# Edge-attention scores, softmax and normalised node updates of a graph layer

A Trainium2 kernel in raw Bass, and a series of changes to it. Each change is traced through the code, then its result is given.

The tensor engine first multiplies node chunks from `xa` by folded weights. One product goes through `pq_sb` to `pq_dram`, and the other is split over the scalar, vector and Pool engines into the three parts of `pk`. The edge loop then runs over pairs of 512-edge groups: the tensor engine sums edge, one-hot and gathered-row terms in `pre`, while the scalar and vector engines apply the sloped activation and reduce head scores into `score`. The Pool engine gathers source rows into the `rows` ring, the sync queue loads edges and indices, and node blocks are interleaved into the same loop. A softmax over all scores and a final loop over `left` follow, and counting semaphores order every buffer between the queues.

## The inputs

The reference program's inputs, by name, type and shape:

~~~text
x: float32 [12500, 128]
src: int32 [412500]
dst: int32 [412500]
edge_attr_64: float32 [412500, 64]
L0_gnn_Wn: float32 [128, 128]
L0_gnn_bn: float32 [128]
L0_gnn_Wq: float32 [128, 128]
L0_gnn_bq: float32 [128]
L0_gnn_Wk: float32 [128, 128]
L0_gnn_bk: float32 [128]
L0_gnn_Wv: float32 [128, 128]
L0_gnn_bv: float32 [128]
L0_gnn_We: float32 [64, 128]
L0_gnn_be: float32 [128]
L0_gnn_A1: float32 [384, 128]
L0_gnn_b1: float32 [128]
L0_gnn_A2: float32 [128, 8]
L0_gnn_b2: float32 [8]
L0_gnn_gamma: float32 [128]
L0_gnn_beta: float32 [128]
~~~

## The kernel

This version passes the check below. Parts that the changes do not touch are left out, as marked.

~~~python
from contextlib import ExitStack
import numpy as np
import concourse.bass as bass
from concourse import mybir
F32 = mybir.dt.float32
BF16 = mybir.dt.bfloat16
I32 = mybir.dt.int32
ALU = mybir.AluOpType
ACT = mybir.ActivationFunctionType
AX_X = mybir.AxisListType.X
RED = bass.bass_isa.ReduceOp
P = 128
GROUP = 512
TILES = GROUP // P
PAIR = 2 * GROUP
PT = PAIR // P
CHUNK = 4
WIDE = 3
EXTRA = 1
QUAD = 4
SLOPE = 0.2
EPS = 1e-5
MORE = 256
KEY = 8192.0
OUT_MORE = P
BLOCK_LAG = 3
XA = 3
FIRST_PAIRS = 3
FIRST = 2 * FIRST_PAIRS
TURN_PAIRS = 4
RING = 2 * TURN_PAIRS
SRC_RING = 4
def largest_divisor(n, most):
    return max(d for d in range(1, most + 1) if n % d == 0)
def over_pairs(eng, pairs, blocks, pair_step, node_step):
    for q in range(FIRST_PAIRS):
        pair_step(q, q % 2, q // 2, None, 0)
    total = (pairs - FIRST_PAIRS) // TURN_PAIRS
    assert total * TURN_PAIRS + FIRST_PAIRS == pairs
    halves = TURN_PAIRS // 2
    with_nodes = -(-(blocks + BLOCK_LAG) // halves)
    peel = -(-BLOCK_LAG // halves)
    full = blocks // halves
    assert total > with_nodes + 1 and full > peel
    def iteration(i, nodes):
        for u in range(TURN_PAIRS):
            n = FIRST_PAIRS + u
            pair_step(n + TURN_PAIRS * i, n % 2, n // 2 + halves * i, u, i)
            if nodes:
                node_step(halves * i + u // 2, u % 2)
    for i in range(peel):
        iteration(i, True)
    with eng.Fori(peel, full) as i:
        iteration(i, True)
    for i in range(full, with_nodes):
        iteration(i, True)
    with eng.Fori(with_nodes, total - 1) as i:
        iteration(i, False)
    iteration(total - 1, False)
def wait(eng, sem, value):
    if not isinstance(value, int) or value > 0:
        eng.wait_ge(sem, value)
def build(nc, x_rows, x_blocks, x_chunks, edges, src_first, src_ring, dst_pairs, dst_spans, src_tiles, dst_tiles, wqT, wkT, weT, wv, wn,
          bn, bq, bk, bv, be, A1, b1, A2, b2, gamma, beta, out, n_edges):
    n_pad, D = x_rows.shape
    H = A2.shape[1]
    DE = weT.shape[1]
# ... lines 68 to 72 left out
    CW = CHUNK * P
# ... lines 74 to 81 left out
    pq_dram = nc.dram_tensor("pq_dram", (n_pad, D), F32).ap()
    y_dram = nc.dram_tensor("y_dram", (n_pad + P, D), F32).ap()
    span_dram = nc.dram_tensor("span_dram", (info_parts * info_cols, 2), I32).ap()
    with ExitStack() as ctx:
        def sb(name, shape, dt):
            return ctx.enter_context(nc.sbuf_tensor(name, shape, dt))
        def ps(name, shape, dt):
            return ctx.enter_context(nc.psum_tensor(name, shape, dt))
        def sem(name):
            return ctx.enter_context(nc.semaphore(name))
# ... lines 92 to 116 left out
        spans = sb("spans", [info_parts, 8, info_cols], I32)
        info = sb("info", [1, groups, 4], I32)
        edge = sb("edge", [P, 2, GROUP], F32)
        dst_b = sb("dst_b", [P, 2, PAIR], I32)
        src_0 = sb("src_0", [P, FIRST * TILES], I32)
        src_i = sb("src_i", [P, SRC_RING, RING * TILES], I32)
        rows_0 = sb("rows_0", [P, FIRST, TILES, P], F32)
        rows = sb("rows", [P, RING, TILES, P], F32)
        onehot = sb("onehot", [P, 2, GROUP], BF16)
        extra = sb("extra", [P, EXTRA, GROUP], BF16)
        sloped = sb("sloped", [P, 2, GROUP], F32)
        hidden = sb("hidden", [P, QUAD, GROUP], F32)
        head_s = sb("head_s", [P, GROUP], F32)
        head_l = sb("head_l", [P, GROUP], F32)
        score = sb("score", [P, tiles + 1], F32)
        cols = sb("cols", [P, 16], F32)
        key = sb("key", [P, key_cols], F32)
        flag = sb("flag", [P, key_cols], F32)
        count_i = sb("count_i", [1, 1], I32)
        tile_i = sb("tile_i", [1, 1], I32)
        seg_col = sb("seg_col", [P, 2], I32)
        seg_f = sb("seg_f", [P, 8], F32)
        seg_to = sb("seg_to", [P, 1], I32)
        seg_st = sb("seg_st", [P, 2, 6], F32)
        seg_m = sb("seg_m", [P, 2, 4], F32)
        node_x = sb("node_x", [P, P], F32)
        node_r = sb("node_r", [P, P], F32)
        node_y = sb("node_y", [P, P], F32)
        node_t = sb("node_t", [P, P], F32)
        node_o = sb("node_o", [P, P], F32)
        node_st = sb("node_st", [P, 2, 6], F32)
# ... lines 148 to 186 left out
        s_pk_hi = sem("pk_high_made")
        s_pk_rest = sem("pk_rest_made")
        s_pk_mid = sem("pk_mid_made")
        s_pk_lo = sem("pk_low_made")
        s_first = sem("first_weights_loaded")
        s_bias = sem("biases_loaded")
        s_late = sem("node_weights_loaded")
        s_y_init = sem("rows_behind_y_written")
        s_edge = [sem(f"edges_loaded{i}") for i in range(2)]
        s_dst = [sem(f"dst_loaded{i}") for i in range(2)]
        s_src_0 = sem("first_src_loaded")
        s_src = [sem(f"src_loaded{i}") for i in range(SRC_RING)]
        s_rows_0 = [sem(f"first_rows_gathered{i}") for i in range(FIRST)]
        s_rows = [sem(f"rows_gathered{i}") for i in range(RING)]
        s_added = sem("rows_added")
        s_pq = sem("source_products_copied")
        s_pq_out = [sem(f"source_products_stored{i}") for i in range(WIDE)]
        s_edge_used = sem("edges_used")
        s_onehot = sem("onehot_ready")
        s_onehot_used = sem("onehot_used")
        s_extra = sem("extra_onehots_ready")
        s_extra_used = sem("extra_onehots_used")
        s_sloped = sem("sloped_ready")
        s_hidden = sem("hidden_ready")
        s_heads = sem("heads_ready")
        s_head_s = sem("heads_sloped")
        s_head_l = sem("heads_relued")
        s_head_t = sem("heads_turned")
        s_b2_zero = sem("head_biases_cleared")
        s_wide_a2 = sem("wide_head_weights_made")
        s_score = sem("scores_ready")
        s_soft = sem("softmax_steps")
# ... lines 219 to 254 left out
        EDGE_WEIGHTS, NODE_WEIGHTS = 3 + QUAD, 6
        quads = -(-pairs // 2)
        def quad_of(q, u, i):
            return q // 2 if isinstance(q, int) else (FIRST_PAIRS + u) // 2 + TURN_PAIRS // 2 * i
        def quad_slot(q, u, back):
            return ((q if u is None else FIRST_PAIRS + u) // 2 - back) % 2
        def valid(b):
            return not isinstance(b, int) or 0 <= b < blocks
        def info_of(eng, g, n, most):
            return eng.value_load(info[0:1, bass.ds(g, 1), n:n + 1].rearrange("a b c -> a (b c)"), min_val=0,
                                  max_val=most)
        def word_of(eng, g):
            return info_of(eng, g, 3, 4 * MORE * MORE - 1)
        def window_of(word, n):
            part = word & (2 * MORE - 1) if n == 0 else word >> (2 * MORE).bit_length() - 1
            return (part & (MORE - 1)).with_bounds(min_val=0, max_val=blocks - 1), part >> MORE.bit_length() - 1
        def rounds_of(eng, g):
            return info_of(eng, g, 1, blocks // EXTRA + 1), info_of(eng, g, 2, groups * (blocks // EXTRA + 1))
        def row_of(eng, t, b, s):
            eng.dma_start(t[:, :], b.rearrange("(a n) -> a n", a=1).to_broadcast([P, b.shape[0]])).then_inc(s, 16)
        SPAN_STEPS = 2 * info_cols + 5
        halves = (0, tiles // 2), (tiles // 2, tiles)
        MADE = 7
        block = ctx.enter_context(nc.Block())
        @block.sync
        def _(sp):
            sp.dma_start(w_in[:, 0, :], wqT).then_inc(s_first, 16)
            sp.dma_start(a1_in[:, :, :], A1.rearrange("(c p) n -> p c n", p=P)).then_inc(s_first, 16)
            sp.dma_start(src_0[:, :], src_first).then_inc(s_src_0, 16)
            def src_load(m, slot):
                sp.dma_start(src_i[:, slot, :], src_ring[bass.ds(m, 1), :, :].rearrange("a p n -> (a p) n")).then_inc(
                    s_src[slot], 16)
            def products_out(c):
                sp.wait_ge(s_pq, c + 1)
                sp.dma_start(pq_dram[c * CW:(c + 1) * CW, :].rearrange("(j p) d -> p j d", p=P),
                             pq_sb[:, c % WIDE, :, :]).then_inc(s_pq_out[c % WIDE], 16)
            def table_step(c):
                wait(sp, s_table, c - XA + 1)
                sp.dma_start(xa[:, c % XA, :], x_chunks[c, :, :]).then_inc(s_xa[c % XA], 16)
                if c >= XA:
                    products_out(c - XA)
                if c == 1:
                    sp.dma_start(span_in, dst_spans).then_inc(s_span_in, 16)
                if c == info_cols + 4:
                    sp.wait_ge(s_span, SPAN_STEPS)
                    sp.dma_start(span_dram.rearrange("(p g) c -> p (g c)", p=info_parts),
                                 spans[:, 6:8, :].rearrange("p a b -> p (a b)")).then_inc(s_span_out, 16)
                if c == info_cols + 6:
                    sp.wait_ge(s_span_out, 16)
                    sp.dma_start(span_row, span_dram[0:groups, :].rearrange("(a g) c -> a g c", a=1)).then_inc(
                        s_span_row, 16)
            for c in range(chunks):
                table_step(c)
            for c in range(chunks - XA, chunks):
                products_out(c)
            for m in range(SRC_RING - 1):
                src_load(m, m)
            sp.dma_start(wv_sb[:, :], wv).then_inc(s_late, 16)
            sp.dma_start(wn_sb[:, :], wn).then_inc(s_late, 16)
            for t, b in ((bv_row, bv), (bn_row, bn), (gamma_row, gamma), (beta_row, beta)):
                row_of(sp, t, b, s_late)
            def pair_step(q, slot, turn):
                wait(sp, s_hidden, 2 * q - 3)
                sp.dma_start(dst_b[:, slot, :],
                             dst_pairs[bass.ds(q, 1), :].to_broadcast([P, PAIR])).then_inc(s_dst[slot], 16)
                wait(sp, s_edge_used, q - 1)
                sp.dma_start(edge[:, slot, :], edges[bass.ds(q, 1), :, :].rearrange("a p n -> (a p) n")).then_inc(
                    s_edge[slot], 16)
            def node_step(i, u):
                if u == 1 and valid(i):
                    wait(sp, s_node_h, i)
                    sp.dma_start(node_x[:, :], x_blocks[bass.ds(i, 1), :, :].rearrange("a p n -> (a p) n")).then_inc(
                        s_node_x, 16)
                if u == 1 and valid(i - 1):
                    wait(sp, s_node_t, 4 * (i - 1))
                    sp.dma_start(node_r[:, :],
                                 x_row_blocks[bass.ds(i - 1, 1), :, :].rearrange("a p n -> (a p) n")).then_inc(
                        s_node_r, 16)
                if u == 0 and valid(i - 2):
                    wait(sp, s_node_y, i - 1)
                    sp.dma_start(y_blocks[bass.ds(i - 2, 1), :, :].rearrange("a p n -> (a p) n"),
                                 node_y[:, :]).then_inc(s_node_y_out, 16)
                if u == 0 and valid(i - 3):
                    wait(sp, s_node_o, i - 2)
                    sp.dma_start(out_blocks[bass.ds(i - 3, 1), :, :].rearrange("a p n -> (a p) n"),
                                 node_o[:, :]).then_inc(s_node_out, 16)
            def turn(i, w, nodes):
                for u in range(TURN_PAIRS):
                    n = FIRST_PAIRS + u
                    pair_step(n + TURN_PAIRS * i, n % 2, n // 2 + TURN_PAIRS // 2 * i)
                    if nodes:
                        node_step(TURN_PAIRS // 2 * i + u // 2, u % 2)
                    if u == 2 and (not isinstance(i, int) or i + SRC_RING - 1 < turns):
                        if not isinstance(i, int) or i > 0:
                            sp.wait_ge(s_added, FIRST + RING * i)
                        src_load(i + SRC_RING - 1, (w + SRC_RING - 1) % SRC_RING)
            def four_turns(j, nodes):
                for w in range(SRC_RING):
                    turn(SRC_RING * j + w, w, nodes)
# ... lines 354 to 382 left out
        def _(pool):
# ... lines 384 to 388 left out
            pool.wait_ge(s_const, 3)
            pool.affine_select(out=ident[:, :], in_=ident[:, :], compare_op=ALU.not_equal, fill=1.0, base=0,
                               pattern=[[-1, P]], channel_multiplier=1).then_inc(s_const, 1)
            pool.affine_select(out=before[:, :], in_=ones_f[:, :], compare_op=ALU.is_gt, fill=0.0, base=0,
                               pattern=[[-1, P]], channel_multiplier=1).then_inc(s_const, 1)
            pool.memset(key[:, :], 0.0).then_inc(s_const, 1)
            pool.memset(flag[:, :], 0.0).then_inc(s_const, 1)
            for c in range(chunks):
                pool.wait_ge(s_pk_mid, c + 1)
                pool.tensor_tensor(pk[:, c * CHUNK:(c + 1) * CHUNK, 2, :],
                                   pk_rest[:, c % WIDE, :].rearrange("p (j d) -> p j d", j=CHUNK),
                                   pk[:, c * CHUNK:(c + 1) * CHUNK, 1, :], ALU.subtract).then_inc(s_pk_lo, 1)
            def gather(to, at, s):
                pool.indirect_dma_start(to, None, pq_dram, bass.IndirectOffsetOnAxis(at, 0)).then_inc(s, 16)
            pool.wait_ge(s_src_0, 16)
            for n in range(WIDE):
                pool.wait_ge(s_pq_out[n], 16 * ((chunks - n + WIDE - 1) // WIDE))
            for g in range(FIRST):
                for k in range(TILES):
                    gather(rows_0[:, g, k, :], src_0[:, g * TILES + k:g * TILES + k + 1], s_rows_0[g])
            def turn(i, w, later):
                pool.wait_ge(s_src[w], 16 * (i // SRC_RING + 1) if isinstance(i, int) else later)
                for r in range(RING):
                    if not isinstance(i, int) or i > 0:
                        pool.wait_ge(s_added, FIRST + RING * i + r - RING + 1)
                        pool.sem_inc(s_passed, 1)
                    for k in range(TILES):
                        at = r * TILES + k
                        gather(rows[:, r, k, :], src_i[:, w, at:at + 1], s_rows[r])
            for w in range(SRC_RING):
                turn(w, w, None)
            with pool.Fori(1, turns // SRC_RING) as j:
                for w in range(SRC_RING):
                    turn(SRC_RING * j + w, w, 16 * j + 16)
            pool.wait_ge(s_soft, 2)
            pool.partition_all_reduce(cols[:, 1:2], cols[:, 0:1], P, RED.max).then_inc(s_max, 1)
            pool.wait_ge(s_counts, 4)
            pool.partition_all_reduce(cols[:, 7:8], cols[:, 6:7], P, RED.add).then_inc(s_counts, 1)
            pool.wait_ge(s_left, 1)
            pool.wait_ge(s_y_init, 16)
            pool.wait_ge(s_node_y_out, 16 * blocks)
            pool.wait_ge(s_node_out, 16 * blocks)
# ... lines 431 to 443 left out
                pool.indirect_dma_start(seg_xs[:, :], None, x_rows,
                                        bass.IndirectOffsetOnAxis(seg_col[:, 0:1], 0)).then_inc(s_seg_xs, 16)
                pool.wait_ge(s_seg, 10 * i + 10)
                pool.sem_inc(s_passed, 1)
                pool.indirect_dma_start(y_dram, bass.IndirectOffsetOnAxis(seg_to[:, 0:1], 0), seg_y[:, :],
                                        None).then_inc(s_seg_y_out, 16)
                pool.wait_ge(s_seg_ln, 11 * i + 11)
                pool.sem_inc(s_passed, 1)
                pool.indirect_dma_start(out, bass.IndirectOffsetOnAxis(seg_to[:, 0:1], 0), seg_o[:, :],
                                        None).then_inc(s_seg_out, 16)
                pool.wait_ge(s_seg_y_out, 16 * i + 16)
                pool.wait_ge(s_seg_out, 16 * i + 16)
        @block.scalar
        def _(act):
            act.dma_start(w_in[:, 1, :], wkT).then_inc(s_first, 16)
            for n, b in enumerate((bq, bk, be, b1)):
                act.dma_start(bcols[:, n:n + 1], b.rearrange("(p a) -> p a", a=1)).then_inc(s_bias, 16)
            act.dma_start(we_in[:, 0, 0:DE], weT).then_inc(s_weights, 16)
            act.dma_start(we_in[:, 1, DE:P], weT).then_inc(s_weights, 16)
            act.dma_start(a2_sb[:, :], A2).then_inc(s_weights, 16)
            act.wait_ge(s_b2_zero, 1)
            for j in range(QUAD):
                act.dma_start(b2_cols[32 * j:32 * j + H, 0:1], b2.rearrange("(p a) -> p a", a=1)).then_inc(
                    s_weights, 16)
            def middle(c):
                act.wait_ge(s_pk_rest, c + 1)
                act.copy(pk[:, c * CHUNK:(c + 1) * CHUNK, 1, :],
                         pk_rest[:, c % WIDE, :].rearrange("p (j d) -> p j d", j=CHUNK)).then_inc(s_pk_mid, 1)
            def table_step(c):
                act.wait_ge(s_table, c + 1)
                act.copy(pk[:, c * CHUNK:(c + 1) * CHUNK, 0, :], wide[c % WIDE][:, :, 1, :]).then_inc(s_pk_hi, 1)
                if c > 0:
                    middle(c - 1)
            for c in range(chunks):
                table_step(c)
            middle(chunks - 1)
            act.wait_ge(s_bias_col, 1)
            act.wait_ge(s_late, 16 * NODE_WEIGHTS)
            act.dma_start(y_dram[n_pad:n_pad + P, :], bn_row[:, :]).then_inc(s_y_init, 16)
            def heads_slope(quad, slot):
                act.wait_ge(s_heads, QUAD * quad + QUAD if not isinstance(quad, int) else
                            min(QUAD * quad + QUAD, groups))
                wait(act, s_head_l, quad)
                act.activation(head_s[:, :], heads[slot], ACT.Identity, bias=b2_cols[:, 1:2],
                               scale=SLOPE).then_inc(s_head_s, 1)
            def pair_step(q, slot, turn, u, i):
                for h in range(2):
                    g = 2 * q + h
                    act.wait_ge(s_added, g + 1)
                    wait(act, s_hidden, g - 1)
                    act.activation(sloped[:, h, :], pre[2 * slot + h], ACT.Identity, bias=bias_col[:, 1:2],
                                   scale=SLOPE).then_inc(s_sloped, 1)
                if slot == 0 and (not isinstance(q, int) or q > 0):
                    heads_slope(quad_of(q, u, i) - 1, quad_slot(q, u, 1))
            def node_step(i, u):
                n, b = (1, i - 1) if u == 0 else (0, i)
                if valid(b):
                    act.wait_ge(s_node_m[n], b + 1)
                    act.activation(node_m[:, n, 2:3], node_m[:, n, 1:2], ACT.Sqrt, bias=cols[:, 12:13]).then_inc(
                        s_node_sd[n], 1)
            over_pairs(act, pairs, blocks, pair_step, node_step)
            heads_slope(quads - 1, (quads - 1) % 2)
            act.wait_ge(s_soft, 3)
            for n, (a, b) in enumerate(halves):
                act.activation(score[:, a:b], score[:, a:b], ACT.Exp, bias=cols[:, 2:3], scale=1.0 / H,
                               accum_out=cols[:, 13 + n:14 + n]).then_inc(s_exp, 1)
            act.wait_ge(s_left, 1)
            left = act.value_load(count_i[0:1, 0:1], min_val=1, max_val=tiles)
            with act.Fori(0, left) as i:
                for n in range(2):
                    act.wait_ge(s_seg_ln, 11 * i + (2, 9)[n])
                    act.activation(seg_m[:, n, 2:3], seg_m[:, n, 1:2], ACT.Sqrt, bias=cols[:, 12:13]).then_inc(
                        s_seg_sd, 1)
        @block.tensor
        def _(pe):
# ... lines 519 to 523 left out
            def table_step(c):
                pe.wait_ge(s_xa[c % XA], 16 * (c // XA + 1))
                if c == 0:
                    pe.wait_ge(s_folded, 1)
                wait(pe, s_pk_rest, c - WIDE + 1)
                wait(pe, s_pq, c - WIDE + 1)
                for j in range(CHUNK):
                    last = pe.matmul(wide[c % WIDE][:, j, :, :].rearrange("p t d -> p (t d)"),
                                     xa[:, c % XA, j * P:(j + 1) * P],
                                     w_fold[:, 0:2, :].rearrange("p t d -> p (t d)"), start=True, stop=True)
                last.then_inc(s_table, 1)
                if c == info_cols:
                    pe.wait_ge(s_bias, 64)
                    for n in range(3):
                        pe.matmul(bias_ps, a1_in[:, n, :], bcols[:, n:n + 1], start=(n == 0), stop=(n == 2))
                    pe.wait_ge(s_weights, 16 * EDGE_WEIGHTS)
                    pe.wait_ge(s_cast, 2)
                    pe.matmul(fold[:, 2, :], we_in[:, 0, :], a1_in[:, 2, :], start=True, stop=True)
                    pe.matmul(fold[:, 3, :], we_in[:, 1, :], a1_in[:, 2, :], start=True, stop=True).then_inc(s_fold, 1)
            for c in range(chunks):
                table_step(c)
            pe.wait_ge(s_pk_lo, chunks)
            pe.wait_ge(s_pk_mid, chunks)
            pe.wait_ge(s_pk_hi, chunks)
            pe.wait_ge(s_const, MADE)
            pe.wait_ge(s_pq, chunks)
            pe.wait_ge(s_wide_a2, 2 + QUAD)
            pe.wait_ge(s_folded, 3)
            pe.wait_ge(s_info, 8)
            pe.sem_inc(s_extra_used, 1)
            flat = pk[:, :, :, :].rearrange("p b c n -> p (b c n)")
            def score_mm(g, j, quad, slot, last=False):
                pe.wait_ge(s_hidden, g + 1)
                if j == 0:
                    wait(pe, s_head_l, quad - 1)
                pe.matmul(heads[slot], a2_wide[:, j, :], hidden[:, j, :], start=(j == 0), stop=(j == QUAD - 1 or last),
                          skip_group_check=True).then_inc(s_heads, 1)
            def heads_turn(quad):
                pe.wait_ge(s_head_l, quad + 1)
                wait(pe, s_score, quad)
                for k in range(TILES):
                    last = pe.transpose(turned[:, k * P:(k + 1) * P], head_l[:, k * P:(k + 1) * P], ident[:, :])
                last.then_inc(s_head_t, 1)
            def add_rows(q, h, slot, u, i):
                g = 2 * q + h
                if isinstance(q, int) and q < FIRST_PAIRS:
                    pe.wait_ge(s_rows_0[g], 64)
                    four = [rows_0[:, g, k, :] for k in range(TILES)]
                else:
                    pe.wait_ge(s_rows[2 * u + h], 64 * (i + 1))
                    four = [rows[:, 2 * u + h, k, :] for k in range(TILES)]
                for k in range(TILES):
                    last = pe.matmul(pre[2 * slot + h][:, k * P:(k + 1) * P], four[k], ident[:, :], is_transpose=True,
                                     start=False, stop=(k == TILES - 1), skip_group_check=True)
                last.then_inc(s_added, 1)
            def pair_step(q, slot, turn, u, i):
                for h in range(2):
                    g = 2 * q + h
                    to = pre[2 * slot + h]
                    if h == 0:
                        pe.wait_ge(s_edge[slot], 16 * (turn + 1))
                    wait(pe, s_hidden, g - QUAD + 1)
                    product = pe.matmul(to, w_fold[:, 2 + h, :], edge[:, slot, :], start=True, stop=False,
                                        skip_group_check=True)
                    if h == 1:
                        product.then_inc(s_edge_used, 1)
                    else:
                        word = word_of(pe, g)
                    first, more = window_of(word, h)
                    pe.wait_ge(s_onehot, g + 1)
                    for c in range(3):
                        last = pe.matmul(to, flat[:, bass.ds(first * (3 * P) + c * P, P)], onehot[:, h, :],
                                         start=False, stop=False, skip_group_check=True)
                    last.then_inc(s_onehot_used, 1)
                    with pe.If(more > 0):
                        n_extra, n_before = rounds_of(pe, g)
                        with pe.Fori(0, n_extra) as r:
                            pe.wait_ge(s_extra, n_before + r + 1)
                            done = (first + r * EXTRA).with_bounds(min_val=0, max_val=blocks - 1)
                            for w in range(EXTRA):
                                for c in range(3):
                                    at = done * (3 * P) + (1 + w) * 3 * P + c * P
                                    last = pe.matmul(to, flat[:, bass.ds(at, P)], extra[:, w, :],
                                                     start=False, stop=False, skip_group_check=True)
                            last.then_inc(s_extra_used, 1)
                    add_rows(q, h, slot, u, i)
                    if h == 1:
                        score_mm(2 * q, 2 * slot, quad_of(q, u, i), quad_slot(q, u, 0))
                        if slot == 1 and (not isinstance(q, int) or q > 1):
                            heads_turn(quad_of(q, u, i) - 1)
                    elif not isinstance(q, int) or q > 0:
                        back = 1 - slot
                        score_mm(2 * q - 1, 2 * (1 - slot) + 1, quad_of(q, u, i) - back, quad_slot(q, u, back))
            def node_step(i, u):
                if u == 0 and valid(i):
                    if isinstance(i, int) and i == 0:
                        pe.wait_ge(s_late, 16 * NODE_WEIGHTS)
                    pe.wait_ge(s_node_x, 16 * (i + 1))
                    wait(pe, s_node_y, i)
                    pe.matmul(node_ps[:, 0:P], node_x[:, :], wn_sb[:, :], start=True, stop=True).then_inc(s_node_h, 1)
            over_pairs(pe, pairs, blocks, pair_step, node_step)
            score_mm(groups - 1, (groups - 1) % QUAD, quads - 1, (quads - 1) % 2, True)
# ... lines 626 to 631 left out
            for c in range(key_cols):
                last = pe.matmul(pre[1][0:key_parts, c:c + 1], nonzero[:, c * key_parts:(c + 1) * key_parts],
                                 ones_b[:, :], start=True, stop=True)
            last.then_inc(s_counts, 1)
            pe.wait_ge(s_left, 1)
            left = pe.value_load(count_i[0:1, 0:1], min_val=1, max_val=tiles)
            with pe.Fori(0, left) as i:
                pe.wait_ge(s_seg_x, 16 * i + 16)
                pe.wait_ge(s_seg, 10 * i + 3)
                pe.matmul(pre[0][:, 0:P], seg_x[:, :], seg_w[:, :], start=True, stop=True).then_inc(s_seg_mm, 1)
                pe.wait_ge(s_seg, 10 * i + 4)
                pe.matmul(pre[0][:, P:2 * P], seg_t[:, :], wv_sb[:, :], start=True, stop=False)
                pe.matmul(pre[0][:, P:2 * P], seg_w[:, :], bv_row[:, :], start=False, stop=True).then_inc(s_seg_mm, 1)
        @block.vector
        def _(dve):
            dve.memset(b2_cols[:, :], 0.0).then_inc(s_b2_zero, 1)
            dve.memset(a2_wide[:, :, :], 0.0).then_inc(s_wide_a2, 1)
            dve.memset(we_in[:, 0, DE:P], 0.0).then_inc(s_cast, 1)
            dve.memset(we_in[:, 1, 0:DE], 0.0).then_inc(s_cast, 1)
            dve.wait_ge(s_iota, 2)
            dve.tensor_copy(iota_f[:, :], iota_i[:, :]).then_inc(s_cast, 1)
            dve.memset(cols[:, 12:13], EPS).then_inc(s_cast, 1)
            dve.memset(zeros_f, 0.0).then_inc(s_zeros, 1)
            dve.wait_ge(s_fold, 1)
            fold = fold_ps.rearrange("p (c n) -> p c n", c=4)
            dve.tensor_copy(w_fold[:, 0:2, :], fold[:, 0:2, :]).then_inc(s_folded, 1)
            sv = span_in.rearrange("p (g n) -> p g n", g=info_cols)
            def table_step(c):
                dve.wait_ge(s_pk_hi, c + 1)
                wait(dve, s_pk_lo, c - WIDE + 1)
                dve.tensor_tensor(pk_rest[:, c % WIDE, :].rearrange("p (j d) -> p j d", j=CHUNK),
                                  wide[c % WIDE][:, :, 1, :],
                                  pk[:, c * CHUNK:(c + 1) * CHUNK, 0, :], ALU.subtract).then_inc(s_pk_rest, 1)
                wait(dve, s_pq_out[c % WIDE], 16 * (c // WIDE))
                dve.tensor_copy(pq_sb[:, c % WIDE, :, :], wide[c % WIDE][:, :, 0, :]).then_inc(s_pq, 1)
                if c < info_cols:
                    if c == 0:
                        dve.wait_ge(s_span_in, 16)
                    for n, op in enumerate((ALU.min, ALU.max)):
                        dve.tensor_reduce(spans[:, n, c:c + 1], sv[:, c, :], AX_X, op).then_inc(s_span, 1)
                if c == info_cols:
                    spans_done()
                if c >= chunks - len(INFO_STEPS):
                    INFO_STEPS[c - chunks + len(INFO_STEPS)]()
            def spans_done():
                dve.wait_ge(s_fold, 2)
                dve.tensor_copy(w_fold[:, 2:4, :], fold[:, 2:4, :]).then_inc(s_folded, 1)
                dve.tensor_tensor(bias_col[:, 0:1], bias_ps, bcols[:, 3:4], ALU.add).then_inc(s_folded, 1)
                dve.wait_ge(s_weights, 16 * EDGE_WEIGHTS)
                dve.wait_ge(s_wide_a2, 1)
                for j in range(QUAD):
                    dve.tensor_copy(a2_wide[:, j, 32 * j:32 * j + H], a2_sb[:, :]).then_inc(s_wide_a2, 1)
                dve.tensor_scalar(b2_cols[:, 1:2], b2_cols[:, 0:1], SLOPE, None, ALU.mult).then_inc(s_wide_a2, 1)
                at = 2 * info_cols
                dve.wait_ge(s_span, at)
# ... lines 687 to 690 left out
                dve.wait_ge(s_span, at + 1)
                dve.tensor_tensor(spans[:, 4, :], spans[:, 3, :], spans[:, 2, :], ALU.subtract).then_inc(s_span, 1)
                dve.wait_ge(s_span, at + 2)
                scale = (1 << 16) // EXTRA + (EXTRA > 1)
# ... lines 695 to 700 left out
            def rounds():
                dve.wait_ge(s_span_row, 16)
                dve.tensor_copy(rounds_f, span_row[:, :, 1]).then_inc(s_info, 1)
                dve.wait_ge(s_info, 1)
                dve.wait_ge(s_zeros, 1)
                dve.tensor_tensor_scan(sums_f, rounds_f, zeros_f, 0.0, ALU.add, ALU.add).then_inc(
                    s_info, 1)
            def rounds_before():
                dve.wait_ge(s_info, 2)
                dve.tensor_copy(info[:, :, 0:2], span_row[:, :, :]).then_inc(s_info, 1)
                dve.tensor_tensor(info[:, :, 2], sums_f, rounds_f, ALU.subtract).then_inc(s_info, 1)
            def words():
                dve.wait_ge(s_info, 4)
                dve.tensor_scalar(rounds_f, rounds_f, 1.0, float(MORE), ALU.min, ALU.mult).then_inc(
                    s_info, 1)
                dve.wait_ge(s_info, 5)
                dve.tensor_tensor(sums_f, rounds_f, info[:, :, 0], ALU.add).then_inc(s_info, 1)
            def double_words():
                dve.wait_ge(s_info, 6)
                dve.scalar_tensor_tensor(out=info[:, 0:groups - 1, 3], in0=sums_f[:, 1:groups], scalar=2.0 * MORE,
                                         in1=sums_f[:, 0:groups - 1], op0=ALU.mult, op1=ALU.add).then_inc(s_info, 1)
                dve.tensor_copy(info[:, groups - 1:groups, 3], sums_f[:, groups - 1:groups]).then_inc(s_info, 1)
            INFO_STEPS = rounds, rounds_before, words, double_words
            for c in range(chunks):
                table_step(c)
            dve.memset(pk[:, blocks:blocks + EXTRA, :, :], 0.0).then_inc(s_cast, 1)
            if n_edges % P:
                dve.tensor_scalar(cols[:, 4:5], iota_f[:, 0:1], float(n_edges % P), -0.5, ALU.is_lt,
# ... lines 729 to 734 left out
            def windows(q, slot, turn, h, word, part):
# ... lines 736 to 738 left out
                    if h == 0:
                        dve.wait_ge(s_dst[slot], 16 * (turn + 1))
                    wait(dve, s_onehot_used, g - 1)
                    dve.tensor_scalar(onehot[:, h, :], dst, iota_f[:, bass.ds(first, 1)], None,
                                      ALU.is_equal).then_inc(s_onehot, 1)
# ... lines 744 to 753 left out
            def relu(g, h, j):
                dve.wait_ge(s_sloped, g + 1)
                wait(dve, s_heads, g - QUAD + 1)
                dve.scalar_tensor_tensor(out=hidden[:, j, :], in0=pre[j], scalar=bias_col[:, 0:1],
                                         in1=sloped[:, h, :], op0=ALU.add, op1=ALU.max).then_inc(s_hidden, 1)
            def heads_relu(quad, slot):
                dve.wait_ge(s_head_s, quad + 1)
                wait(dve, s_head_t, quad)
                dve.scalar_tensor_tensor(out=head_l[:, :], in0=heads[slot], scalar=b2_cols[:, 0:1], in1=head_s[:, :],
                                         op0=ALU.add, op1=ALU.max).then_inc(s_head_l, 1)
            def scores(quad, of=QUAD):
                dve.wait_ge(s_head_t, quad + 1)
                by_head = turned.rearrange("p (k j r) -> p j k r", k=TILES, j=QUAD)
                dve.tensor_reduce(score[:, bass.ds(quad * (QUAD * TILES), of * TILES)].rearrange(
                    "p (j k) -> p j k", k=TILES), by_head[:, 0:of, :, 0:H], AX_X, ALU.add).then_inc(s_score, 1)
            def pair_step(q, slot, turn, u, i):
                word = word_of(dve, 2 * q + 1)
                if not isinstance(q, int) or q > 0:
                    relu(2 * q - 1, 1, 2 * (1 - slot) + 1)
                if slot == 1 and (not isinstance(q, int) or q > 1):
                    heads_relu(quad_of(q, u, i) - 1, quad_slot(q, u, 1))
                if slot == 0 and (not isinstance(q, int) or q > 2):
                    scores(quad_of(q, u, i) - 2)
                windows(q, slot, turn, 1, word, 0)
                relu(2 * q, 0, 2 * slot)
                if not isinstance(q, int) or q < pairs - 1:
                    windows(q + 1, 1 - slot, turn + slot, 0, word, 1)
            def moments(n, b, rows_of, waited):
                waited()
                dve.bn_stats(node_st[:, n, :], rows_of[:, :]).then_inc(s_node_st[n], 1)
                dve.wait_ge(s_node_st[n], b + 1)
                dve.sem_inc(s_passed, 1)
                dve.bn_aggr(node_m[:, n, 0:2], node_st[:, n, :]).then_inc(s_node_m[n], 1)
            def inverse(n, b):
                dve.wait_ge(s_node_sd[n], b + 1)
                dve.reciprocal(node_m[:, n, 3:4], node_m[:, n, 2:3]).then_inc(s_node_inv[n], 1)
                dve.wait_ge(s_node_inv[n], b + 1)
            def node_step(i, u):
                if u == 0 and valid(i - 1):
                    b = i - 1
                    inverse(0, b)
                    wait(dve, s_node_o, b)
                    dve.tensor_scalar(node_t[:, :], node_y[:, :], node_m[:, 0, 0:1], node_m[:, 0, 3:4], ALU.subtract,
                                      ALU.mult).then_inc(s_node_t, 1)
                    dve.wait_ge(s_node_t, 4 * b + 1)
                    dve.tensor_tensor(node_t[:, :], node_t[:, :], gamma_row[:, :], ALU.mult).then_inc(s_node_t, 1)
                    dve.wait_ge(s_node_t, 4 * b + 2)
                    dve.tensor_tensor(node_t[:, :], node_t[:, :], beta_row[:, :], ALU.add).then_inc(s_node_t, 1)
                    dve.wait_ge(s_node_t, 4 * b + 3)
                    dve.wait_ge(s_node_r, 16 * (b + 1))
                    dve.tensor_tensor(node_t[:, :], node_t[:, :], node_r[:, :], ALU.add).then_inc(s_node_t, 1)
                    moments(1, b, node_t, lambda: dve.wait_ge(s_node_t, 4 * b + 4))
                if u == 1 and valid(i - 1):
                    b = i - 1
                    inverse(1, b)
                    wait(dve, s_node_out, 16 * b)
                    dve.tensor_scalar(node_o[:, :], node_t[:, :], node_m[:, 1, 0:1], node_m[:, 1, 3:4], ALU.subtract,
                                      ALU.mult).then_inc(s_node_o, 1)
                if u == 1 and valid(i):
                    if isinstance(i, int) and i == 0:
                        dve.wait_ge(s_late, 16 * NODE_WEIGHTS)
                    dve.wait_ge(s_node_h, i + 1)
                    wait(dve, s_node_y_out, 16 * i)
                    dve.tensor_tensor(node_y[:, :], node_ps[:, 0:P], bn_row[:, :], ALU.add).then_inc(s_node_y, 1)
                    moments(0, i, node_y, lambda: dve.wait_ge(s_node_y, i + 1))
            windows(0, 0, 0, 0, word_of(dve, 0), 0)
# ... lines 820 to 858 left out
            dve.tensor_reduce(cols[:, 6:7], flag[:, :], AX_X, ALU.add).then_inc(s_counts, 1)
            dve.tensor_scalar(key[0:kp, :], key[0:kp, :], iota_f[0:kp, 0:1], None, ALU.subtract).then_inc(s_seg_key, 1)
            dve.wait_ge(s_seg_key, 1)
            dve.tensor_tensor(key[:, :], key[:, :], flag[:, :], ALU.mult).then_inc(s_seg_key, 1)
# ... lines 863 to 867 left out
            with dve.Fori(0, left) as i:
# ... lines 869 to 889 left out
                dve.tensor_reduce(seg_f[:, 2:3], seg_s[:, :], AX_X, ALU.max).then_inc(s_seg, 1)
                dve.tensor_tensor(seg_f[:, 3:4], iota_f[:, 0:1], seg_f[:, 1:2], ALU.subtract).then_inc(s_seg, 1)
                dve.wait_ge(s_seg, 10 * i + 7)
                dve.tensor_scalar(seg_f[:, 4:5], seg_f[:, 3:4], float(n_pad), seg_f[:, 2:3], ALU.add,
# ... lines 894 to 900 left out
                for n, v in enumerate((seg_y, seg_x)):
# ... lines 902 to 909 left out
                    dve.tensor_scalar((seg_x if n == 0 else seg_o)[:, :], v[:, :], seg_m[:, n, 0:1], seg_m[:, n, 3:4],
                                      ALU.subtract, ALU.mult).then_inc(s_seg_ln, 1)
                    if n == 0:
                        dve.wait_ge(s_seg_ln, at + 4)
# ... lines 914 to 922 left out
_ROWS = ("x_rows", "x_blocks", "x_chunks", "edges", "src_first", "src_ring", "dst_pairs", "dst_spans", "src_tiles", "dst_tiles", "wqT", "wkT",
# ... lines 924 to 952 left out
def kernel(**inputs):
    import concourse.bacc as bacc
    from concourse.bass_utils import run_bass_kernel_spmd
    n, d = inputs["x"].shape
    arrays = {f"in_{k}_dram": a for k, a in lay_out(**inputs).items()}
    nc = bacc.Bacc("TRN2", target_bir_lowering=False, num_devices=1)
    args = [nc.dram_tensor(k, a.shape, mybir.dt.from_np(a.dtype), kind="ExternalInput").ap() for k, a in arrays.items()]
    rows = arrays["in_x_rows_dram"].shape[0] + OUT_MORE
    out = nc.dram_tensor("out_0_dram", (rows, d), F32, kind="ExternalOutput").ap()
    build(nc, *args, out, inputs["edge_attr_64"].shape[0])
    r = run_bass_kernel_spmd(nc, [arrays], core_ids=[0])
    return r.results[0]["out_0_dram"][:n]
~~~

## The check

Each version is built for the chip and then run in the instruction-level simulator with its race detector on. The run must end, and the outputs must be finite and agree with the reference within bounds. A version can fail by a data race (a PSUM bank conflict among them), a semaphore race, a deadlock, NaN or inf, wrong values, a read of memory that it has not written, or a refusal by the build. The simulator fills memory that was never written with NaN and refuses most reads of bytes that still belong to an earlier tile.

## Change 1, to the kernel above

~~~diff
--- before.py
+++ after.py
@@ -30,6 +30,7 @@
 TURN_PAIRS = 4
 RING = 2 * TURN_PAIRS
 SRC_RING = 4
+PACE = 1024
 def largest_divisor(n, most):
     return max(d for d in range(1, most + 1) if n % d == 0)
 def over_pairs(eng, pairs, blocks, pair_step, node_step):
@@ -129,6 +130,7 @@
         head_s = sb("head_s", [P, GROUP], F32)
         head_l = sb("head_l", [P, GROUP], F32)
         score = sb("score", [P, tiles + 1], F32)
+        pace = sb("pace", [P, PACE], F32)
         cols = sb("cols", [P, 16], F32)
         key = sb("key", [P, key_cols], F32)
         flag = sb("flag", [P, key_cols], F32)
@@ -199,6 +201,7 @@
         s_rows_0 = [sem(f"first_rows_gathered{i}") for i in range(FIRST)]
         s_rows = [sem(f"rows_gathered{i}") for i in range(RING)]
         s_added = sem("rows_added")
+        s_pace = sem("pool_paused")
         s_pq = sem("source_products_copied")
         s_pq_out = [sem(f"source_products_stored{i}") for i in range(WIDE)]
         s_edge_used = sem("edges_used")
@@ -295,6 +298,23 @@
                     products_out(c - XA)
                 if c == 1:
                     sp.dma_start(span_in, dst_spans).then_inc(s_span_in, 16)
+                if c == 2:
+                    for m in range(SRC_RING - 1):
+                        src_load(m, m)
+                    for n, b in enumerate((bq, bk, be, b1)):
+                        sp.dma_start(bcols[:, n:n + 1], b.rearrange("(p a) -> p a", a=1)).then_inc(s_bias, 16)
+                    sp.dma_start(we_in[:, 0, 0:DE], weT).then_inc(s_weights, 16)
+                    sp.dma_start(we_in[:, 1, DE:P], weT).then_inc(s_weights, 16)
+                    sp.dma_start(a2_sb[:, :], A2).then_inc(s_weights, 16)
+                    sp.wait_ge(s_b2_zero, 1)
+                    for j in range(QUAD):
+                        sp.dma_start(b2_cols[32 * j:32 * j + H, 0:1], b2.rearrange("(p a) -> p a", a=1)).then_inc(
+                            s_weights, 16)
+                if c == 3:
+                    sp.dma_start(wv_sb[:, :], wv).then_inc(s_late, 16)
+                    sp.dma_start(wn_sb[:, :], wn).then_inc(s_late, 16)
+                    for t, b in ((bv_row, bv), (bn_row, bn), (gamma_row, gamma), (beta_row, beta)):
+                        row_of(sp, t, b, s_late)
                 if c == info_cols + 4:
                     sp.wait_ge(s_span, SPAN_STEPS)
                     sp.dma_start(span_dram.rearrange("(p g) c -> p (g c)", p=info_parts),
@@ -307,12 +327,6 @@
                 table_step(c)
             for c in range(chunks - XA, chunks):
                 products_out(c)
-            for m in range(SRC_RING - 1):
-                src_load(m, m)
-            sp.dma_start(wv_sb[:, :], wv).then_inc(s_late, 16)
-            sp.dma_start(wn_sb[:, :], wn).then_inc(s_late, 16)
-            for t, b in ((bv_row, bv), (bn_row, bn), (gamma_row, gamma), (beta_row, beta)):
-                row_of(sp, t, b, s_late)
             def pair_step(q, slot, turn):
                 wait(sp, s_hidden, 2 * q - 3)
                 sp.dma_start(dst_b[:, slot, :],
@@ -456,15 +470,6 @@
         @block.scalar
         def _(act):
             act.dma_start(w_in[:, 1, :], wkT).then_inc(s_first, 16)
-            for n, b in enumerate((bq, bk, be, b1)):
-                act.dma_start(bcols[:, n:n + 1], b.rearrange("(p a) -> p a", a=1)).then_inc(s_bias, 16)
-            act.dma_start(we_in[:, 0, 0:DE], weT).then_inc(s_weights, 16)
-            act.dma_start(we_in[:, 1, DE:P], weT).then_inc(s_weights, 16)
-            act.dma_start(a2_sb[:, :], A2).then_inc(s_weights, 16)
-            act.wait_ge(s_b2_zero, 1)
-            for j in range(QUAD):
-                act.dma_start(b2_cols[32 * j:32 * j + H, 0:1], b2.rearrange("(p a) -> p a", a=1)).then_inc(
-                    s_weights, 16)
             def middle(c):
                 act.wait_ge(s_pk_rest, c + 1)
                 act.copy(pk[:, c * CHUNK:(c + 1) * CHUNK, 1, :],
@@ -644,13 +649,13 @@
                 pe.matmul(pre[0][:, P:2 * P], seg_w[:, :], bv_row[:, :], start=False, stop=True).then_inc(s_seg_mm, 1)
         @block.vector
         def _(dve):
-            dve.memset(b2_cols[:, :], 0.0).then_inc(s_b2_zero, 1)
-            dve.memset(a2_wide[:, :, :], 0.0).then_inc(s_wide_a2, 1)
             dve.memset(we_in[:, 0, DE:P], 0.0).then_inc(s_cast, 1)
             dve.memset(we_in[:, 1, 0:DE], 0.0).then_inc(s_cast, 1)
             dve.wait_ge(s_iota, 2)
             dve.tensor_copy(iota_f[:, :], iota_i[:, :]).then_inc(s_cast, 1)
             dve.memset(cols[:, 12:13], EPS).then_inc(s_cast, 1)
+            dve.memset(a2_wide[:, :, :], 0.0).then_inc(s_wide_a2, 1)
+            dve.memset(b2_cols[:, :], 0.0).then_inc(s_b2_zero, 1)
             dve.memset(zeros_f, 0.0).then_inc(s_zeros, 1)
             dve.wait_ge(s_fold, 1)
             fold = fold_ps.rearrange("p (c n) -> p c n", c=4)
~~~

The change moves the bias, edge-weight, node-weight and first `src_i` loads into early table steps of the sync queue, moves the `a2_wide` and `b2_cols` memsets later, and declares `pace` and `s_pace`. Two things are to be checked: whether `s_b2_zero` is reached without anything the sync queue issues after waiting on it, and whether every early-loaded buffer is free of other use when its load lands.

`s_b2_zero` gets its one increment from the `b2_cols` memset, and the only wait ahead of it on the vector queue is `dve.wait_ge(s_iota, 2)`. That same wait already precedes the `w_fold` copy, which gives `s_folded` 1, which `table_step(0)` on the tensor engine needs for `s_table` 1, which sync step 3 awaits. Sync steps 0 to 2 have `c - XA + 1` at -2, -1 and 0, so they wait for nothing before `sp.wait_ge(s_b2_zero, 1)`. No circle forms.

The four `b2` loads follow the sole `b2_cols` memset. The `we_in` loads fill columns `0:DE` and `DE:P` of its two halves, and the memsets fill the others. Counts match: four bias loads give 64, seven edge-weight loads give 112, six late loads give 96. `src_i` slots 0 to 2 get one load each, read behind `pool.wait_ge(s_src[w], ...)` at 16 and reloaded behind `s_added`. `s_wide_a2` ends at 1 + 4 + 1 = 6, the awaited `2 + QUAD`. No printed line uses the other loaded buffers before their loads, and their readers come behind these counts, so each load lands in a free buffer and before its readers.

Verdict: it passes the check.

Result: the version passed the check.

## Change 2, on top of change 1

~~~diff
--- before.py
+++ after.py
@@ -203,7 +203,7 @@
         s_added = sem("rows_added")
         s_pace = sem("pool_paused")
         s_pq = sem("source_products_copied")
-        s_pq_out = [sem(f"source_products_stored{i}") for i in range(WIDE)]
+        s_pq_out = sem("source_products_stored")
         s_edge_used = sem("edges_used")
         s_onehot = sem("onehot_ready")
         s_onehot_used = sem("onehot_used")
@@ -290,7 +290,7 @@
             def products_out(c):
                 sp.wait_ge(s_pq, c + 1)
                 sp.dma_start(pq_dram[c * CW:(c + 1) * CW, :].rearrange("(j p) d -> p j d", p=P),
-                             pq_sb[:, c % WIDE, :, :]).then_inc(s_pq_out[c % WIDE], 16)
+                             pq_sb[:, c % WIDE, :, :]).then_inc(s_pq_out, 16)
             def table_step(c):
                 wait(sp, s_table, c - XA + 1)
                 sp.dma_start(xa[:, c % XA, :], x_chunks[c, :, :]).then_inc(s_xa[c % XA], 16)
@@ -415,8 +415,7 @@
             def gather(to, at, s):
                 pool.indirect_dma_start(to, None, pq_dram, bass.IndirectOffsetOnAxis(at, 0)).then_inc(s, 16)
             pool.wait_ge(s_src_0, 16)
-            for n in range(WIDE):
-                pool.wait_ge(s_pq_out[n], 16 * ((chunks - n + WIDE - 1) // WIDE))
+            pool.wait_ge(s_pq_out, 16 * chunks)
             for g in range(FIRST):
                 for k in range(TILES):
                     gather(rows_0[:, g, k, :], src_0[:, g * TILES + k:g * TILES + k + 1], s_rows_0[g])
@@ -425,7 +424,9 @@
                 for r in range(RING):
                     if not isinstance(i, int) or i > 0:
                         pool.wait_ge(s_added, FIRST + RING * i + r - RING + 1)
+                        wait(pool, s_pace, RING * i + r - RING)
                         pool.sem_inc(s_passed, 1)
+                        pool.memset(pace[:, :], 0.0).then_inc(s_pace, 1)
                     for k in range(TILES):
                         at = r * TILES + k
                         gather(rows[:, r, k, :], src_i[:, w, at:at + 1], s_rows[r])
@@ -667,7 +668,7 @@
                 dve.tensor_tensor(pk_rest[:, c % WIDE, :].rearrange("p (j d) -> p j d", j=CHUNK),
                                   wide[c % WIDE][:, :, 1, :],
                                   pk[:, c * CHUNK:(c + 1) * CHUNK, 0, :], ALU.subtract).then_inc(s_pk_rest, 1)
-                wait(dve, s_pq_out[c % WIDE], 16 * (c // WIDE))
+                wait(dve, s_pq_out, 16 * (c - WIDE + 1))
                 dve.tensor_copy(pq_sb[:, c % WIDE, :, :], wide[c % WIDE][:, :, 0, :]).then_inc(s_pq, 1)
                 if c < info_cols:
                     if c == 0:
~~~

The change replaces the per-slot `s_pq_out` semaphores with one shared semaphore, rewrites the waits on it, and adds a `pace` memset counted by `s_pace` to the Pool turns. Two things are to be checked: whether `s_pq_out` at `16 * (c - WIDE + 1)` proves that the store reading `pq_sb` slot `c % WIDE` has finished, and whether the awaited `s_pace` value equals the memsets already issued.

The store of chunk `c` reads `pq_sb` slot `c % WIDE`, with `WIDE` = 3, and adds 16 to the one `s_pq_out`. Before copying chunk 3 into slot 0, the vector queue waits for `16 * (c - WIDE + 1)` = 16, meant as the store of chunk 0. The sync queue issues that store in step 3. It issues the store of chunk 1 in step 4, once `s_table` and `s_pq` are 2, without waiting for the first store. Both conditions can hold before the vector queue's wait, since chunks 0 to 2 are copied ahead of it.

The Trainium skill's page "DMA: Bandwidth & Descriptors" says that a DMA's 16 comes from engines finishing independently, and that two DMAs in flight can fill one count together. So 16 can be reached with increments of chunk 1's store while chunk 0's store still reads slot 0.

The `s_pace` value is right: `RING * (i - 1) + r` memsets precede slot `r` of turn `i`. The shared semaphore breaks the version, because the copy of chunk 3 may overwrite products still being stored.

Verdict: it fails with a semaphore race.

Result: the version failed with a semaphore race.

~~~text
SemaphoreRace: DVE (I-10422) waits for semaphore $152 source_products_stored >= 16, which can be met by SP (I-77) (incremented it to 16) and also by SP (I-87) (incremented it to 32): on hardware the wait may pass after either.
~~~

## Change 3, on top of change 1

~~~diff
--- before.py
+++ after.py
@@ -425,7 +425,9 @@
                 for r in range(RING):
                     if not isinstance(i, int) or i > 0:
                         pool.wait_ge(s_added, FIRST + RING * i + r - RING + 1)
+                        wait(pool, s_pace, RING * i + r - RING)
                         pool.sem_inc(s_passed, 1)
+                        pool.memset(pace[:, :], 0.0).then_inc(s_pace, 1)
                     for k in range(TILES):
                         at = r * TILES + k
                         gather(rows[:, r, k, :], src_i[:, w, at:at + 1], s_rows[r])
~~~

The change makes each Pool turn after the first wait on `s_pace` and clear `pace`, incrementing `s_pace`, before each slot's gathers. Two things are to be checked: whether `RING * i + r - RING` equals the number of `pace` memsets issued earlier, in unrolled and looped turns alike, and whether each gather into `rows` is still issued only after the `s_added` wait that frees its slot.

The branch runs for turns 1 and up, and each of its 8 slots issues one `pool.memset(pace[:, :], 0.0)` with one increment of `s_pace`. Slot `r` of turn `i` comes after `i - 1` full turns and `r` slots, so `8 * (i - 1) + r` memsets precede it, equal to `RING * i + r - RING`. Turns 1 to 3 are unrolled and issue 24. The loop starts at `j` = 1, where turn 4, slot 0 awaits 32 + 0 - 8 = 24. The wait covers the Pool engine's own earlier memsets, so it completes and orders each write of `pace` after the last.

Slot `r` of `rows` last held group `FIRST + RING * (i - 1) + r`. `add_rows` increments `s_added` once per group, on its fourth transpose, and the Trainium skill's page "TensorE: Matmul & The Clock Gate" says matmuls complete in program order. The count after that group is `FIRST + RING * i + r - RING + 1`, the awaited value: 7 for turn 1, slot 0, which group 6 used. The new lines sit between this wait and the gathers, so every gather of turn 1 and later still follows it; turn 0 fills slots that no group has used.

Verdict: it passes the check.

Result: the version passed the check.
